# A change to a kernel

A Trainium2 kernel in Tile. Each change is traced through the code before it is run; then its result is given, and at the end why.

## The inputs

From the reference program:

~~~python
kernel_name = 'mk_recurrent_d2_jaxref_r8_4ca49e'
~~~

The reference program's inputs, by name, type and shape:

~~~text
L0_attn_x: float32 [2, 1024, 256]
L0_attn_W_Q: float32 [256, 256]
L0_attn_W_K: float32 [128, 256]
L0_attn_W_V: float32 [128, 256]
L0_attn_W_O: float32 [256, 256]
L0_ffn_lut: float32 [16]
L0_ffn_gate_idx: int32 [688, 256]
L0_ffn_up_idx: int32 [688, 256]
L0_ffn_down_idx: int32 [256, 688]
L1_attn_Wx: float32 [256, 256]
L1_attn_Ww: float32 [256, 256]
L1_attn_bw: float32 [256]
L1_attn_Wk: float32 [256, 256]
L1_attn_Wv: float32 [256, 256]
L1_attn_Wr: float32 [256, 256]
L1_attn_Wout: float32 [256, 256]
L1_attn_gamma: float32 [256]
L1_attn_beta: float32 [256]
L1_ffn_gate_w: float32 [8, 256]
L1_ffn_expert_gate: float32 [8, 176, 256]
L1_ffn_expert_up: float32 [8, 176, 256]
L1_ffn_expert_down: float32 [8, 256, 176]
L1_ffn_shared_gate: float32 [352, 256]
L1_ffn_shared_up: float32 [352, 256]
L1_ffn_shared_down: float32 [256, 352]
~~~

## The kernel

This version passes the check below. Parts that the changes do not touch are left out, as marked.

~~~python
import math
from contextlib import ExitStack
import numpy as np
import concourse.bass as bass
import concourse.tile as tile
from concourse import mybir
from concourse.bass import ts
from concourse._compat import with_exitstack
F32 = mybir.dt.float32
I32 = mybir.dt.int32
AF = mybir.ActivationFunctionType
ALU = mybir.AluOpType
AX = mybir.AxisListType
P = 128
B = 2
S = 1024
NT = B * S
NTC = NT // P
CPB = S // P
E = 256
KC = E // P
NBLK = NT // 512
BC = 512 // P
EPS = 1e-5
HD = 16
KV = 8
SLOT = 32
NQT = 4
HS = 24
INTER = 688
LUT = 16
F0 = [(i * P, min(P, INTER - i * P)) for i in range((INTER + P - 1) // P)]
NF0 = len(F0)
NLEV = 7
NE = 8
EI = 176
EXP_CH = NE * EI
SH_CH = 2 * EI
MOE_CH = EXP_CH + SH_CH
F1 = [(i * P, min(P, MOE_CH - i * P)) for i in range((MOE_CH + P - 1) // P)]
NF1 = len(F1)
NFE = EXP_CH // P
C_ID, C_SEL, C_LEV, C_ST = 0, P, 2 * P, 2 * P + 8 * P
C_PRIO = C_ST + P
C_ALL = C_PRIO + NE
@with_exitstack
def two_layer_kernel(
    ctx: ExitStack,
    tc: tile.TileContext,
    x_d,
    wqkv_d,
    wo_d,
    rope_d,
    lut_d,
    idx_d,
    w1_d,
    gb_d,
# ... lines 58 to 66 left out
):
    nc = tc.nc
    pers = ctx.enter_context(tc.tile_pool(name="pers", bufs=1))
    big = ctx.enter_context(tc.tile_pool(name="big", bufs=3, space=bass.MemoryType.PSUM))
    acc = ctx.enter_context(tc.tile_pool(name="acc", bufs=2, space=bass.MemoryType.PSUM))
    def bank2(name):
        return big.tile([P, 2, 512], F32, tag="big", name=name)
    def bank1(name):
        return acc.tile([P, 512], F32, tag="acc", name=name)
    xs = pers.tile([P, NTC, E], F32, name="xs")
    x_v = x_d.rearrange("(c p) e -> p c e", p=P)
    for n in range(NBLK):
        nc.sync.dma_start(xs[:, ts(n, BC), :], x_v[:, ts(n, BC), :])
    cst = pers.tile([P, C_ALL], F32, name="cst")
    nc.gpsimd.dma_start(cst, cst_d)
    ident = cst[:, C_ID : C_ID + P]
    densel = cst[:, C_SEL : C_SEL + P]
    levels = cst[:, C_LEV : C_LEV + 8 * P]
    after = cst[:, C_ST : C_ST + P]
    prio = cst[:, C_PRIO : C_PRIO + NE]
    epst = pers.tile([P, 1], F32, name="epst")
    nc.vector.memset(epst, EPS)
    onet = pers.tile([P, 1], F32, name="onet")
    nc.vector.memset(onet, 1.0)
    xnT = pers.tile([P, KC, NT], F32, name="xnT")
    s_sb = pers.tile([P, NTC, E], F32, name="s_sb")
    small = ctx.enter_context(tc.tile_pool(name="small", bufs=2))
    def row_stats(mv, src, name):
        st = small.tile([P, 6], F32, tag="bst", name=f"bst_{name}", bufs=4)
        nc.vector.bn_stats(st, src)
        nc.vector.bn_aggr(mv, st)
    def inv_std(mv, n, name):
        sd = small.tile([P, NTC], F32, tag="sd", name=f"sd_{name}")
        nc.scalar.activation(sd[:, :n], mv[:, :n, 1], AF.Sqrt, bias=epst)
        rstd = small.tile([P, NTC], F32, tag="rstd", name=f"rstd_{name}")
        nc.vector.reciprocal(rstd[:, :n], sd[:, :n])
        return rstd
    def norm_stats(rows, name):
        mv = small.tile([P, NTC, 2], F32, tag="mv", name=f"mv_{name}")
        for k, src in enumerate(rows):
            row_stats(mv[:, k, :], src, f"{name}_{k}")
        return mv, inv_std(mv, len(rows), name)
    def normalize(out, src, mv, rstd, k):
        nc.vector.tensor_scalar(
            out, src, mv[:, k, 0:1], rstd[:, k : k + 1], ALU.subtract, ALU.mult
        )
    def transpose_block(srcs, name):
        ps = bank2(name)
        for kc in range(KC):
            for k, s in enumerate(srcs):
                nc.tensor.transpose(ps[:, kc, ts(k, P)], s[:, ts(kc, P)], ident)
        return ps
    with tc.tile_pool(name="ffw", bufs=1) as ffw:
        wlut = ffw.tile([P, 2 * KC * INTER + NF0 * E], F32, name="wlut")
        wg0 = wlut[:, 0 : KC * INTER].rearrange("p (k f) -> p k f", k=KC)
        wu0 = wlut[:, KC * INTER : 2 * KC * INTER].rearrange("p (k f) -> p k f", k=KC)
        wd0 = wlut[:, 2 * KC * INTER :].rearrange("p (k f) -> p k f", k=NF0)
        with tc.tile_pool(name="att", bufs=1) as att, tc.tile_pool(
            name="att2", bufs=2
        ) as att2:
            wqkv = att.tile([P, KC, 512], F32, name="wqkv")
            nc.scalar.dma_start(wqkv, wqkv_d)
            rope = att.tile([P, 2, CPB, 8], F32, name="rope")
            nc.scalar.dma_start(rope, rope_d)
            lut = att.tile([P, LUT], F32, name="lut")
            nc.gpsimd.dma_start(lut, lut_d)
            wo = att.tile([P, NQT, E], F32, name="wo")
            nc.gpsimd.dma_start(wo, wo_d)
            for n in range(NBLK):
                tcs = list(range(n * BC, (n + 1) * BC))
                mv, rstd = norm_stats([xs[:, t, :] for t in tcs], f"a{n}")
                rows = []
                for k, t in enumerate(tcs):
                    xn = att2.tile([P, E], F32, tag="xn", name=f"xn0_{t}", bufs=4)
                    normalize(xn, xs[:, t, :], mv, rstd, k)
                    rows.append(xn)
                ps = transpose_block(rows, f"xnTp_{n}")
                nc.scalar.copy(xnT[:, :, ts(n, 512)], ps)
            LSTEP = wlut.shape[1] // 16
            codes = {}
            def decode(piece, j):
                at = slice(piece * LSTEP, (piece + 1) * LSTEP)
                if j == 0:
                    codes[piece] = att2.tile([P, LSTEP], I32, tag="idx", name=f"idx_{piece}")
                    nc.sync.dma_start(codes[piece], idx_d[:, at])
                dst = wlut[:, at]
                if j:
                    dst = att2.tile([P, LSTEP], F32, tag="pick", name=f"pick_{piece}_{j}")
                nc.vector.tensor_scalar(
                    dst, codes[piece], float(j), lut[:, j : j + 1], ALU.is_equal, ALU.mult
                )
                if j:
                    nc.gpsimd.tensor_tensor(wlut[:, at], wlut[:, at], dst, ALU.add)
            vpad = att.tile([P, NTC, KV, SLOT], F32, name="vpad")
            nc.gpsimd.memset(vpad, 0.0)
            nc.gpsimd.memset(vpad[:, :, :, HD : HD + 1], 1.0)
            knat = []
            for k in range(2):
                kn = att.tile([P, KV, SLOT], F32, name=f"knat{k}")
                nc.gpsimd.memset(kn, 0.0)
                nc.gpsimd.memset(kn[:, :, HD : HD + 1], -1.0)
                knat.append(kn)
            def prepare(b):
                qn = att2.tile([P, CPB, 2 * KV, SLOT], F32, tag="qn", name=f"qn_{b}")
                nc.gpsimd.memset(qn, 0.0)
                kT = att2.tile([P, 2, S], F32, tag="kT", name=f"kT_{b}")
                for c in range(CPB):
                    t = b * CPB + c
                    ps = bank1(f"qkv_{t}")
                    for kc in range(KC):
                        nc.tensor.matmul(
                            ps,
                            xnT[:, kc, ts(t, P)],
                            wqkv[:, kc, :],
                            start=(kc == 0),
                            stop=(kc == KC - 1),
                        )
                    nc.scalar.copy(
                        vpad[:, t, :, 0:HD],
                        ps[:, 384:512].rearrange("p (k d) -> p k d", d=HD),
                    )
                    qk = ps[:, 0:384].rearrange("p (h d) -> p h d", d=8)
                    cs = att2.tile([P, 2, HS, 8], F32, tag="cs", name=f"cs_{t}")
                    sn = att2.tile([P, 2, HS, 8], F32, tag="sn", name=f"sn_{t}")
                    for dst, which in ((cs, 0), (sn, 1)):
                        nc.vector.tensor_tensor(
                            dst.rearrange("p a h d -> p (a h) d"),
                            qk,
                            rope[:, which, c : c + 1, :].to_broadcast([P, 2 * HS, 8]),
                            ALU.mult,
                        )
                    kn = knat[c % 2]
                    for dst, hs in (
                        (qn[:, c, :, :], slice(0, 2 * KV)),
                        (kn, slice(2 * KV, HS)),
                    ):
                        nc.gpsimd.tensor_tensor(
                            dst[:, :, 0:8], cs[:, 0, hs, :], sn[:, 1, hs, :], ALU.subtract
                        )
                        nc.gpsimd.tensor_tensor(
                            dst[:, :, 8:16], cs[:, 1, hs, :], sn[:, 0, hs, :], ALU.add
                        )
                    pk = bank1(f"kTp_{t}")
                    for j in range(2):
                        nc.tensor.transpose(pk[:, ts(j, P)], kn[:, ts(j, 4), :], ident)
                    nc.scalar.copy(
                        kT[:, :, ts(c, P)], pk[:, 0:256].rearrange("p (j s) -> p j s", j=2)
                    )
                return qn, kT
            groups = [(b, T) for b in range(B) for T in range(NQT)]
            qns, kTs, ctxs = {}, {}, {}
            def turn_queries(g, tag):
                b, T = groups[g]
                ps = bank2(f"{tag}p_{g}")
                for c in range(CPB):
                    nc.tensor.transpose(
                        ps[:, c // 4, ts(c % 4, P)], qns[b][:, c, ts(T, 4), :], ident
                    )
                qT = att2.tile([P, 2, 512], F32, tag=tag, name=f"{tag}_{g}")
                nc.scalar.copy(qT, ps)
                return qT
            def find_max(g, qT, u):
                b, T = groups[g]
                c, i = divmod(u, 4)
                at = slice(SLOT * i, SLOT * (i + 1))
                ps = bank2(f"mx_{g}_{u}")
                for h in range(2):
                    nc.tensor.matmul(
                        ps[:, h, :],
                        qT[at, c // 4, ts(c % 4, P)],
                        kTs[b][at, T // 2, ts(h, 512)],
                        start=True,
                        stop=True,
                    )
                nc.vector.tensor_reduce(
                    qns[b][:, c, 4 * T + i, HD : HD + 1], ps, AX.XY, ALU.max
                )
            def weigh(g, qT, u):
                b, T = groups[g]
                h, c, pair = u // 16, (u // 2) % 8, u % 2
                ps = bank2(f"sc_{g}_{u}")
                for k in range(2):
                    i = 2 * pair + k
                    at = slice(SLOT * i, SLOT * (i + 1))
                    nc.tensor.matmul(
                        ps[:, k, :],
                        kTs[b][at, T // 2, ts(c, P)],
                        qT[at, h, :],
                        start=True,
                        stop=True,
                    )
                e = att2.tile([P, 2, 512], F32, tag="e", name=f"e_{g}_{u}")
                nc.scalar.activation(e, ps, AF.Exp, scale=1.0 / math.sqrt(E))
                return e
            def gather(g, u, e, cx):
                b, T = groups[g]
                c, pair = (u // 2) % 8, u % 2
                for k in range(2):
                    i = 2 * pair + k
                    nc.tensor.matmul(
                        cx[SLOT * i : SLOT * (i + 1), :],
                        vpad[:, b * CPB + c, 4 * (T // 2) + i, :],
                        e[:, k, :],
                        start=(c == 0),
                        stop=(c == CPB - 1),
                    )
            def finish(g, h, cx):
                b, T = groups[g]
                cs = att2.tile([P, 512], F32, tag="cxs", name=f"cxs_{g}_{h}", bufs=1)
                nc.vector.tensor_copy(cs, cx)
                pd = bank1(f"den_{g}_{h}")
                nc.tensor.matmul(pd, densel, cs, start=True, stop=True)
                rd = att2.tile([P, 512], F32, tag="rd", name=f"rd_{g}_{h}", bufs=1)
                nc.vector.reciprocal(rd, pd)
                nc.gpsimd.tensor_tensor(ctxs[b][:, T, ts(h, 512)], cs, rd, ALU.mult)
            def project(b):
                for c in range(CPB):
                    t = b * CPB + c
                    ps = bank1(f"so_{t}")
                    for T in range(NQT):
                        nc.tensor.matmul(
                            ps[:, 0:E],
                            ctxs[b][:, T, ts(c, P)],
                            wo[:, T, :],
                            start=(T == 0),
                            stop=(T == NQT - 1),
                        )
                    nc.scalar.copy(s_sb[:, t, :], ps[:, 0:E])
            qns[0], kTs[0] = prepare(0)
            before = turn_queries(0, "qTa")
            for u in range(32):
                find_max(0, before, u)
            qns[1], kTs[1] = prepare(1)
            for g in range(len(groups)):
                b, T = groups[g]
                if T == 0:
                    ctxs[b] = att.tile([P, NQT, S], F32, tag="ctx", name=f"ctx_{b}")
                qT = turn_queries(g, "qTb")
                ahead = g + 1 < len(groups)
                if ahead:
                    before = turn_queries(g + 1, "qTa")
                last = None
                cx = None
                for u in range(32):
                    e = weigh(g, qT, u)
                    if ahead:
                        find_max(g + 1, before, u)
                    if last is not None:
                        gather(g, u - 1, last, cx)
                        if u == 16:
                            finish(g, 0, cx)
                    if u % 16 == 0:
                        cx = bank1(f"cx_{g}_{u // 16}")
                    last = e
                    decode(2 * g + u // 16, u % 16)
                gather(g, 31, last, cx)
                finish(g, 1, cx)
                if T == NQT - 1:
                    project(b)
        with tc.tile_pool(name="ff0", bufs=2) as ff0:
            for n in range(NBLK):
                hT = ff0.tile([P, NF0, 512], F32, tag="hT", name=f"h0_{n}")
                for f, (lo, sz) in enumerate(F0):
                    ps = bank2(f"gu0_{n}_{f}")
                    for which, w in ((0, wg0), (1, wu0)):
                        for kc in range(KC):
                            nc.tensor.matmul(
                                ps[:sz, which, :],
                                w[:, kc, lo : lo + sz],
                                xnT[:, kc, ts(n, 512)],
                                start=(kc == 0),
                                stop=(kc == KC - 1),
                            )
                    sg = ff0.tile([P, 512], F32, tag="sg", name=f"sg0_{n}_{f}")
                    nc.scalar.activation(sg[:sz], ps[:sz, 0, :], AF.Silu)
                    nc.vector.tensor_tensor(hT[:sz, f, :], sg[:sz], ps[:sz, 1, :], ALU.mult)
                for k in range(BC):
                    t = n * BC + k
# ... lines 345 to 353 left out
                    g = ff0.tile([P, E], F32, tag="g", name=f"g0_{t}")
                    nc.scalar.activation(g, po[:, 0:E], AF.Silu)
                    sgt = ff0.tile([P, E], F32, tag="sgt", name=f"sgt0_{t}")
                    nc.gpsimd.tensor_tensor(sgt, s_sb[:, t, :], g, ALU.mult)
                    nc.gpsimd.tensor_tensor(xs[:, t, :], xs[:, t, :], sgt, ALU.add)
    moe = ctx.enter_context(tc.tile_pool(name="moe", bufs=1))
    wg1 = moe.tile([P, KC, MOE_CH], F32, name="wg1")
    wu1 = moe.tile([P, KC, MOE_CH], F32, name="wu1")
    esel = moe.tile([NE, EXP_CH], F32, name="esel")
    comb = moe.tile([P, NTC, NE], F32, name="comb")
    with tc.tile_pool(name="rec", bufs=1) as rec, tc.tile_pool(name="rec2", bufs=2) as rec2:
        gate = rec.tile([P, KC, NE], F32, name="gate")
        nc.sync.dma_start(gate, gate_d)
        gb = rec.tile([P, 2, KC], F32, name="gb")
        nc.sync.dma_start(gb, gb_d)
        w1 = rec.tile([P, KC, 6, E], F32, name="w1")
        nc.sync.dma_start(w1, w1_d)
        bw = rec.tile([P, E], F32, name="bw")
        nc.sync.dma_start(bw, bw_d)
        msk = rec.tile([P, NLEV, P], I32, name="msk")
# ... lines 374 to 377 left out
        def normed(t, name):
            xn = rec2.tile([P, E], F32, tag="xn", name=name, bufs=4)
            normalize(xn, xs[:, t, :], mva, ra, t)
            return xn
        mva, ra = norm_stats([xs[:, t, :] for t in range(NTC)], "b")
        mvb = small.tile([P, NTC, 2], F32, tag="mvb", name="mvb", bufs=1)
# ... lines 384 to 401 left out
        RS = [P, NTC, NE]
        def wide(ap):
            return ap.unsqueeze(2).to_broadcast(RS)
        def rt(name, shape=RS):
            return rec.tile(shape, F32, name=name)
# ... lines 407 to 416 left out
        tops, hots = [], []
# ... lines 418 to 437 left out
        def block(n):
            rows, tcs = [], list(range(n * BC, (n + 1) * BC))
            for t in tcs:
                xn = normed(t, f"xn1b_{t}")
                x2 = rec2.tile([P, E], F32, tag="x2", name=f"x2_{t}", bufs=4)
# ... lines 443 to 445 left out
            x2T = rec.tile([P, KC, 512], F32, tag="x2T", name=f"x2T_{n}")
            for kc in range(KC):
# ... lines 448 to 454 left out
                )
            def project_T(which, name):
                pp = bank2(name)
                for m in range(KC):
                    for kc in range(KC):
                        nc.tensor.matmul(
                            pp[:, m, :],
                            w1[:, kc, which, ts(m, P)],
                            x2T[:, kc, :],
                            start=(kc == 0),
                            stop=(kc == KC - 1),
                        )
                return pp
            wxT = rec.tile([P, KC, 512], F32, tag="tmp", name=f"wxT_{n}")
            nc.vector.tensor_copy(wxT, project_T(0, f"wxp_{n}"))
            rT = rec2.tile([P, KC, 512], F32, tag="rT", name=f"rT_{n}")
            nc.scalar.activation(rT, project_T(1, f"rp_{n}"), AF.Sigmoid)
            kT = rec2.tile([P, KC, 512], F32, tag="kT1", name=f"kT1_{n}")
            nc.vector.tensor_copy(kT, project_T(2, f"kp_{n}"))
            kv = rec2.tile([P, BC, 2 * E], F32, tag="kv", name=f"kv_{n}")
            z = rec2.tile([P, BC, E], F32, tag="z", name=f"z_{n}")
# ... lines 476 to 495 left out
            az = rec.tile([P, BC, E], F32, tag="tmp", name=f"az_{n}")
# ... lines 497 to 501 left out
        st, blocks = [], {}
        for b in range(B):
            s = rec.tile([P, 2, P], F32, name=f"state{b}")
            nc.gpsimd.memset(s, 0.0)
            st.append(s)
        for c in range(CPB):
            for b in range(B):
# ... lines 509 to 515 left out
                for m in range(2):
# ... lines 517 to 525 left out
                    d = rec2.tile([P, 8, P], F32, tag=f"dec{m}", name=f"d_{t}_{m}")
# ... lines 527 to 529 left out
                    k = rec2.tile([P, NLEV, P], F32, tag=f"kdec{m}", name=f"k_{t}_{m}")
# ... lines 531 to 536 left out
                    end = rec2.tile([P, 1], F32, tag=f"end{m}", name=f"end_{t}_{m}")
# ... lines 538 to 546 left out
                kend = rec2.tile([P, E], F32, tag="kend", name=f"ke_{t}")
                nc.scalar.activation(kend, pe[:, 0:E], AF.Exp, scale=-1.0)
                nc.gpsimd.tensor_tensor(kend, kend, kv[:, k4, 0:E], ALU.mult)
                w = rec2.tile([P, 2, 2, P], F32, tag="w", name=f"w_{t}")
# ... lines 551 to 595 left out
                yT = rec2.tile([P, 2, P], F32, tag="yT", name=f"yT_{t}")
# ... lines 597 to 623 left out
    with tc.tile_pool(name="ff1", bufs=2) as ff1:
        out_v = out_d.rearrange("(c p) e -> p c e", p=P)
        wd1 = ff1.tile([P, NF1, E], F32, name="wd1", bufs=1)
        nc.sync.dma_start(wd1, wd_d)
        for n in range(NBLK):
            combT = ff1.tile([NE, 512], F32, tag="combT", name=f"combT_{n}")
# ... lines 630 to 635 left out
            hT = ff1.tile([P, NF1, 512], F32, tag="hT1", name=f"h1_{n}")
            for f, (lo, sz) in enumerate(F1):
# ... lines 638 to 647 left out
                sg = ff1.tile([P, 512], F32, tag="sg1", name=f"sg1_{n}_{f}")
# ... lines 649 to 660 left out
            for k in range(BC):
# ... lines 662 to 671 left out
                g = ff1.tile([P, E], F32, tag="g1", name=f"g1_{t}")
                nc.scalar.activation(g, po[:, 0:E], AF.Silu)
                nc.gpsimd.tensor_tensor(g, s_sb[:, t, :], g, ALU.mult)
                o = ff1.tile([P, E], F32, tag="o", name=f"o_{t}")
                nc.gpsimd.tensor_tensor(o, xs[:, t, :], g, ALU.add)
                nc.sync.dma_start(out_v[:, t, :], o)
def _chunks(w, n):
    return np.ascontiguousarray(w.reshape((n, P) + w.shape[1:]).swapaxes(0, 1))
def _qkv_rows():
    q = np.empty((2, 2 * KV, 8), np.int64)
    k = np.empty((2, KV, 8), np.int64)
    for half in range(2):
# ... lines 684 to 692 left out
    return q, k, v
def _constants():
    f = np.float32
    pos = np.arange(S, dtype=f)
    freq = f(1.0) / np.power(f(10000.0), np.arange(0, 8, dtype=f) * f(2.0) / f(HD))
    ang = (pos[:, None] * freq[None, :]).astype(f)
    rope = np.stack([_chunks(np.cos(ang).astype(f), CPB), _chunks(np.sin(ang).astype(f), CPB)], 1)
# ... lines 700 to 715 left out
    cst[:, C_PRIO:] = np.arange(NE, 0, -1)
    esel = np.zeros((NE, EXP_CH), f)
    esel[np.arange(EXP_CH) // EI, np.arange(EXP_CH)] = 1.0
    return rope, cst, esel, msk
def _arrays(i):
    rq, rk, rv = _qkv_rows()
    wq, wk, wv = i["L0_attn_W_Q"], i["L0_attn_W_K"], i["L0_attn_W_V"]
    qk = np.concatenate([wq[rq], wk[rk]], axis=1).reshape(384, E)
    wqkv = np.concatenate([qk, wv[rv].reshape(P, E)], axis=0).T
    wo = np.zeros((P, NQT, E), np.float32)
    for T in range(NQT):
        for s in range(4):
            head = (4 * (T // 2) + s) * 2 + T % 2
            wo[SLOT * s : SLOT * s + HD, T, :] = i["L0_attn_W_O"][:, head * HD : (head + 1) * HD].T
    down = np.zeros((NF0 * P, E), i["L0_ffn_down_idx"].dtype)
    down[:INTER] = i["L0_ffn_down_idx"].T
    idx = np.concatenate(
        [
            _chunks(i["L0_ffn_gate_idx"].T, KC).reshape(P, -1),
            _chunks(i["L0_ffn_up_idx"].T, KC).reshape(P, -1),
            _chunks(down, NF0).reshape(P, -1),
        ],
        axis=1,
    )
    w1 = np.stack([i[f"L1_attn_{n}"] for n in ("Wx", "Wr", "Wk", "Wv", "Ww", "Wout")], axis=1)
    gb = np.stack([i["L1_attn_gamma"].reshape(KC, P).T, i["L1_attn_beta"].reshape(KC, P).T], 1)
    def rows(experts, shared):
        return np.concatenate([i[experts].reshape(EXP_CH, E), i[shared]], axis=0).T
    wd = np.zeros((NF1 * P, E), np.float32)
    wd[:EXP_CH] = i["L1_ffn_expert_down"].transpose(0, 2, 1).reshape(EXP_CH, E)
    wd[EXP_CH:MOE_CH] = i["L1_ffn_shared_down"].T
    rope, cst, esel, msk = _constants()
    arrays = {
        "x": i["L0_attn_x"].reshape(NT, E),
# ... lines 750 to 766 left out
def kernel(**inputs):
# ... lines 768 to 771 left out
    args = [
        nc.dram_tensor(n, a.shape, mybir.dt.from_np(a.dtype), kind="ExternalInput").ap()
        for n, a in arrays.items()
    ]
    out = nc.dram_tensor("out_x", (NT, E), F32, kind="ExternalOutput").ap()
# ... lines 777 to 781 left out
~~~

## The check

Each version is built for the chip and then run in the instruction-level simulator with its race detector on. The run must end, and the outputs must be finite and agree with the reference within bounds. A version can fail by a data race, a semaphore race, a deadlock, NaN or inf, wrong values, a read of memory that it has not written, or a refusal by the build. The simulator fills memory that was never written with NaN and refuses most reads of bytes that still belong to an earlier tile. Tile gives a tile its slot at its first write; tiles of one tag take their slots in the order in which the code first writes them, while other ready work may be reordered; a deadlock over slots is found when the kernel is built.

## Change 1, to the kernel above

~~~diff
--- before.py
+++ after.py
@@ -31,6 +31,7 @@
 LUT = 16
 F0 = [(i * P, min(P, INTER - i * P)) for i in range((INTER + P - 1) // P)]
 NF0 = len(F0)
+WLUT = 2 * KC * INTER + NF0 * E
 NLEV = 7
 NE = 8
 EI = 176
@@ -43,6 +44,309 @@
 C_ID, C_SEL, C_LEV, C_ST = 0, P, 2 * P, 2 * P + 8 * P
 C_PRIO = C_ST + P
 C_ALL = C_PRIO + NE
+def attention(nc, tc, xs, xnT, s_sb, wlut, ident, epst, wqkv_d, rope_d, lut_d, idx_d, wo_d):
+    with ExitStack() as st:
+        att = st.enter_context(tc.tile_pool(name="att", bufs=1))
+        att2 = st.enter_context(tc.tile_pool(name="att2", bufs=2))
+        psum = bass.MemoryType.PSUM
+        one = st.enter_context(tc.tile_pool(name="one", bufs=3, space=psum))
+        two = st.enter_context(tc.tile_pool(name="two", bufs=2, space=psum))
+        ctxp = st.enter_context(tc.tile_pool(name="ctxp", bufs=1, space=psum))
+        st.enter_context(tc.manual_schedule())
+        def bank(name):
+            return one.tile([P, 512], F32, tag="one", name=name)
+        wqkv = att.tile([P, KC, 512], F32, name="wqkv")
+        nc.scalar.dma_start(wqkv, wqkv_d)
+        rope = att.tile([P, 2, CPB, 8], F32, name="rope")
+        nc.scalar.dma_start(rope, rope_d)
+        lut = att.tile([P, LUT], F32, name="lut")
+        nc.gpsimd.dma_start(lut, lut_d)
+        wo = att.tile([P, KC, E], F32, name="wo")
+        nc.gpsimd.dma_start(wo, wo_d)
+        knat = []
+        for k in range(4):
+            kn = att.tile([P, KV, SLOT], F32, name=f"knat{k}")
+            nc.gpsimd.memset(kn, 0.0)
+            nc.gpsimd.memset(kn[:, :, HD : HD + 1], -1.0)
+            knat.append(kn)
+        qns, kTs = [], []
+        for b in range(B):
+            qns.append(att.tile([P, NQT, CPB, 4, SLOT], F32, name=f"qn{b}"))
+            kTs.append(att.tile([P, 2, S], F32, name=f"kT{b}"))
+        vpad = att.tile([P, NTC, KV, SLOT], F32, name="vpad")
+        nc.gpsimd.memset(qns[0], 0.0)
+        nc.gpsimd.memset(vpad[:, 0:CPB], 0.0)
+        nc.gpsimd.memset(vpad[:, 0:CPB, :, HD : HD + 1], 1.0)
+        nc.gpsimd.memset(qns[1], 0.0)
+        nc.gpsimd.memset(vpad[:, CPB:NTC], 0.0)
+        nc.gpsimd.memset(vpad[:, CPB:NTC, :, HD : HD + 1], 1.0)
+        mvs, rstds = [], []
+        def stats(b):
+            mv = att.tile([P, CPB, 2], F32, name=f"mv_a{b}")
+            for c in range(CPB):
+                bst = att2.tile([P, 6], F32, tag="bst", name=f"bst_a{b}_{c}", bufs=4)
+                nc.vector.bn_stats(bst, xs[:, b * CPB + c, :])
+                nc.vector.bn_aggr(mv[:, c, :], bst)
+            rstd = att.tile([P, CPB], F32, name=f"rstd_a{b}")
+            nc.scalar.activation(rstd, mv[:, :, 1], AF.Sqrt, bias=epst)
+            nc.vector.reciprocal(rstd, rstd)
+            mvs.append(mv)
+            rstds.append(rstd)
+        xns, rots = {}, {}
+        def norm(b, c):
+            t = b * CPB + c
+            xn = att2.tile([P, E], F32, tag="xn", name=f"xn0_{t}", bufs=4)
+            nc.vector.tensor_scalar(
+                xn, xs[:, t, :], mvs[b][:, c, 0:1], rstds[b][:, c : c + 1], ALU.subtract, ALU.mult
+            )
+            xns[t] = xn
+        def turn_x(b, c):
+            t = b * CPB + c
+            ps = bank(f"xnTp_{t}")
+            for kc in range(KC):
+                for k in range(2):
+                    nc.tensor.transpose(
+                        ps[:, (2 * kc + k) * P : (2 * kc + k + 1) * P], xns[t + k][:, ts(kc, P)], ident
+                    )
+            nc.scalar.copy(
+                xnT[:, :, t * P : (t + 2) * P], ps.rearrange("p (k s) -> p k s", k=KC)
+            )
+        def qkv(b, c):
+            t = b * CPB + c
+            ps = bank(f"qkv_{t}")
+            for kc in range(KC):
+                nc.tensor.matmul(
+                    ps, xnT[:, kc, ts(t, P)], wqkv[:, kc, :], start=(kc == 0), stop=(kc == KC - 1)
+                )
+            qk = ps[:, 0:384].rearrange("p (h d) -> p h d", d=8)
+            cs = att2.tile([P, 2, HS, 8], F32, tag="cs", name=f"cs_{t}", bufs=1)
+            sn = att2.tile([P, 2, HS, 8], F32, tag="sn", name=f"sn_{t}", bufs=1)
+            for dst, which in ((cs, 0), (sn, 1)):
+                nc.vector.tensor_tensor(
+                    dst.rearrange("p a h d -> p (a h) d"),
+                    qk,
+                    rope[:, which, c : c + 1, :].to_broadcast([P, 2 * HS, 8]),
+                    ALU.mult,
+                )
+            nc.scalar.copy(
+                vpad[:, t, :, 0:HD], ps[:, 384:512].rearrange("p (k d) -> p k d", d=HD)
+            )
+            kn = knat[c % 4]
+            for dst, hs in (
+                (kn, slice(2 * KV, HS)),
+                (qns[b][:, :, c], slice(0, 2 * KV)),
+            ):
+                def heads(a):
+                    return a if dst is kn else a.rearrange("p (t i) d -> p t i d", i=4)
+                nc.gpsimd.tensor_tensor(
+                    dst[..., 0:8], heads(cs[:, 0, hs, :]), heads(sn[:, 1, hs, :]), ALU.subtract
+                )
+                nc.gpsimd.tensor_tensor(
+                    dst[..., 8:16], heads(cs[:, 1, hs, :]), heads(sn[:, 0, hs, :]), ALU.add
+                )
+        def turn_k(b, c):
+            pk = bank(f"kTp_{b}_{c}")
+            pkv = pk.rearrange("p (j k s) -> p j k s", j=2, k=2)
+            for j in range(2):
+                for k in range(2):
+                    nc.tensor.transpose(
+                        pkv[:, j, k, :], knat[(c + k) % 4][:, ts(j, 4), :], ident
+                    )
+            nc.scalar.copy(
+                kTs[b][:, :, c * P : (c + 2) * P], pk.rearrange("p (j s) -> p j s", j=2)
+            )
+        LSTEP = WLUT // 8
+        codes = {}
+        def decode(piece, j):
+            at = slice(piece * LSTEP, (piece + 1) * LSTEP)
+            if j == 0:
+                codes[piece] = att2.tile([P, LSTEP], I32, tag="idx", name=f"idx_{piece}")
+                nc.sync.dma_start(codes[piece], idx_d[:, at])
+            dst = wlut[:, at]
+            if j:
+                dst = att2.tile([P, LSTEP], F32, tag="pick", name=f"pick_{piece}_{j}")
+            nc.vector.tensor_scalar(
+                dst, codes[piece], float(j), lut[:, j : j + 1], ALU.is_equal, ALU.mult
+            )
+            if j:
+                nc.gpsimd.tensor_tensor(wlut[:, at], wlut[:, at], dst, ALU.add)
+        GROUPS = B * NQT
+        UNITS = 16 * GROUPS
+        qTs, tops, es, cxs, cts, ctxs = {}, {}, {}, {}, {}, {}
+        def turn_q(g, h, tag):
+            b, T = divmod(g, NQT)
+            ps = bank(f"{tag}p_{g}_{h}")
+            for c in range(BC):
+                nc.tensor.transpose(ps[:, ts(c, P)], qns[b][:, T, BC * h + c], ident)
+            qT = att2.tile([P, 512], F32, tag=tag, name=f"{tag}_{g}_{h}")
+            nc.scalar.copy(qT, ps)
+            qTs[tag, g, h] = qT
+        def largest(n, pair):
+            g, u = divmod(n, 16)
+            b, T = divmod(g, NQT)
+            c, half = divmod(u, 2)
+            if half == 0 and pair == 0:
+                tops[g, c] = att2.tile([P, 2, 4], F32, tag="top", name=f"top_{g}_{c}", bufs=4)
+            ps = two.tile([P, 2, 512], F32, tag="two", name=f"mx_{n}_{pair}")
+            qT = qTs["qTa", g, c // BC]
+            for k in range(2):
+                i = 2 * pair + k
+                at = slice(SLOT * i, SLOT * (i + 1))
+                nc.tensor.matmul(
+                    ps[:, k, :],
+                    qT[at, ts(c % BC, P)],
+                    kTs[b][at, T // 2, ts(half, 512)],
+                    start=True,
+                    stop=True,
+                )
+            nc.vector.tensor_reduce(
+                tops[g, c][:, half, ts(pair, 2)], ps, AX.X, ALU.max
+            )
+            if half == 1 and pair == 1:
+                top = tops.pop((g, c))
+                nc.vector.tensor_tensor(
+                    qns[b][:, T, c, :, HD], top[:, 0, :], top[:, 1, :], ALU.max
+                )
+        def weigh(n, i):
+            g, u = divmod(n, 16)
+            b, T = divmod(g, NQT)
+            h, c = divmod(u, 8)
+            at = slice(SLOT * i, SLOT * (i + 1))
+            ps = bank(f"sc_{n}_{i}")
+            nc.tensor.matmul(
+                ps, kTs[b][at, T // 2, ts(c, P)], qTs["qTb", g, h][at, :], start=True, stop=True
+            )
+            e = att2.tile([P, 512], F32, tag="e", name=f"e_{n}_{i}", bufs=13)
+            nc.scalar.activation(e, ps, AF.Exp, scale=1.0 / math.sqrt(E))
+            es[n, i] = e
+        def gather(n):
+            if n < 0:
+                return
+            g, u = divmod(n, 16)
+            b, T = divmod(g, NQT)
+            h, c = divmod(u, 8)
+            if c == 0:
+                cxs[g, h] = ctxp.tile([P, 512], F32, tag="cx", name=f"cx_{g}_{h}")
+            for i in range(4):
+                nc.tensor.matmul(
+                    cxs[g, h][SLOT * i : SLOT * (i + 1), :],
+                    vpad[:, b * CPB + c, 4 * (T // 2) + i, :],
+                    es.pop((n, i)),
+                    start=(c == 0),
+                    stop=(c == CPB - 1),
+                )
+            if c == CPB - 1:
+                ct = att2.tile([P, 512], F32, tag="ct", name=f"ct_{g}_{h}", bufs=1)
+                nc.scalar.copy(ct, cxs.pop((g, h)))
+                cts[g, h] = ct
+        def divide(g, h):
+            b, T = divmod(g, NQT)
+            if b not in ctxs:
+                ctxs[b] = att.tile([P, CPB, E], F32, tag="ctx", name=f"ctx_{b}")
+            ps = bank(f"ctp_{g}_{h}")
+            ct = cts.pop((g, h))
+            for c in range(BC):
+                nc.tensor.transpose(ps[:, ts(c, P)], ct[:, ts(c, P)], ident)
+            psv = ps.rearrange("p (c i d) -> p c i d", c=BC, i=4)
+            rd = att2.tile([P, BC, 4, 1], F32, tag="rd", name=f"rd_{g}_{h}")
+            nc.vector.reciprocal(rd, psv[:, :, :, HD : HD + 1])
+            nc.vector.tensor_tensor(
+                ctxs[b][:, ts(h, BC), ts(T, 4 * HD)].rearrange("p c (i d) -> p c i d", i=4),
+                psv[:, :, :, 0:HD],
+                rd.to_broadcast([P, BC, 4, HD]),
+                ALU.mult,
+            )
+        def project(b, c):
+            t = b * CPB + c
+            ps = bank(f"cTp_{t}")
+            for kc in range(KC):
+                nc.tensor.transpose(ps[:, ts(kc, P)], ctxs[b][:, c, ts(kc, P)], ident)
+            cT = att2.tile([P, KC, P], F32, tag="cT", name=f"cT_{t}")
+            nc.scalar.copy(cT, ps[:, 0:E].rearrange("p (k s) -> p k s", k=KC))
+            po = bank(f"so_{t}")
+            for kc in range(KC):
+                nc.tensor.matmul(
+                    po[:, 0:E], cT[:, kc, :], wo[:, kc, :], start=(kc == 0), stop=(kc == KC - 1)
+                )
+            nc.scalar.copy(s_sb[:, t, :], po[:, 0:E])
+        AHEAD = 12
+        stats(0)
+        for c in range(0, CPB + 4, 2):
+            if c < CPB:
+                norm(0, c)
+                norm(0, c + 1)
+                turn_x(0, c)
+            if 2 <= c < CPB + 2:
+                qkv(0, c - 2)
+                qkv(0, c - 1)
+            if c >= 4:
+                turn_k(0, c - 4)
+        stats(1)
+        fill, proj = [], []
+        for c in range(0, CPB, 2):
+            fill += [
+                lambda c=c: (norm(1, c), norm(1, c + 1)),
+                lambda c=c: turn_x(1, c),
+                lambda c=c: qkv(1, c),
+                lambda c=c: qkv(1, c + 1),
+                None,
+                lambda c=c: turn_k(1, c),
+            ]
+        decodes = [(piece, j) for piece in range(8) for j in range(LUT)]
+        turn_q(0, 0, "qTa")
+        turn_q(0, 1, "qTa")
+        for n in range(AHEAD):
+            largest(n, 0)
+            largest(n, 1)
+            if n == AHEAD - 2:
+                turn_q(0, 0, "qTb")
+        for n in range(0, UNITS + 2, 2):
+            on = n < UNITS
+            a, m = n, n + AHEAD
+            ahead = m < UNITS
+            def top(k, pair):
+                if ahead:
+                    largest(m + k, pair)
+            def wt(k, i):
+                if on:
+                    weigh(a + k, i)
+            wt(0, 3)
+            top(0, 0)
+            wt(1, 2)
+            wt(1, 3)
+            top(1, 0)
+            for _ in range(3 if n % 4 else 2):
+                if decodes and on:
+                    decode(*decodes.pop(0))
+            wt(0, 2)
+            wt(1, 0)
+            if (n + 2) % 8 == 0 and n + 2 < UNITS:
+                turn_q((n + 2) // 16, (n + 2) // 8 % 2, "qTb")
+            if (m + 2) % 8 == 0 and m + 2 < UNITS:
+                turn_q((m + 2) // 16, (m + 2) // 8 % 2, "qTa")
+            gather(a - 2)
+            wt(1, 1)
+            top(0, 1)
+            wt(0, 0)
+            top(1, 1)
+            wt(0, 1)
+            gather(a - 1)
+            if fill:
+                f = fill.pop(0)
+                if f:
+                    f()
+            for f in proj[:2]:
+                f()
+            del proj[:2]
+            late = a - 6
+            if late > 0 and late % 8 == 0:
+                g, h = divmod(late // 8 - 1, 2)
+                divide(g, h)
+                if h == 1 and g % NQT == NQT - 1:
+                    proj += [lambda b=g // NQT, c=c: project(b, c) for c in range(CPB)]
+        divide(GROUPS - 1, 1)
+        for c in range(CPB):
+            project(B - 1, c)
 @with_exitstack
 def two_layer_kernel(
     ctx: ExitStack,
@@ -67,8 +371,6 @@
 ):
     nc = tc.nc
     pers = ctx.enter_context(tc.tile_pool(name="pers", bufs=1))
-    big = ctx.enter_context(tc.tile_pool(name="big", bufs=3, space=bass.MemoryType.PSUM))
-    acc = ctx.enter_context(tc.tile_pool(name="acc", bufs=2, space=bass.MemoryType.PSUM))
     def bank2(name):
         return big.tile([P, 2, 512], F32, tag="big", name=name)
     def bank1(name):
@@ -117,212 +419,15 @@
                 nc.tensor.transpose(ps[:, kc, ts(k, P)], s[:, ts(kc, P)], ident)
         return ps
     with tc.tile_pool(name="ffw", bufs=1) as ffw:
-        wlut = ffw.tile([P, 2 * KC * INTER + NF0 * E], F32, name="wlut")
+        wlut = ffw.tile([P, WLUT], F32, name="wlut")
         wg0 = wlut[:, 0 : KC * INTER].rearrange("p (k f) -> p k f", k=KC)
         wu0 = wlut[:, KC * INTER : 2 * KC * INTER].rearrange("p (k f) -> p k f", k=KC)
         wd0 = wlut[:, 2 * KC * INTER :].rearrange("p (k f) -> p k f", k=NF0)
-        with tc.tile_pool(name="att", bufs=1) as att, tc.tile_pool(
-            name="att2", bufs=2
-        ) as att2:
-            wqkv = att.tile([P, KC, 512], F32, name="wqkv")
-            nc.scalar.dma_start(wqkv, wqkv_d)
-            rope = att.tile([P, 2, CPB, 8], F32, name="rope")
-            nc.scalar.dma_start(rope, rope_d)
-            lut = att.tile([P, LUT], F32, name="lut")
-            nc.gpsimd.dma_start(lut, lut_d)
-            wo = att.tile([P, NQT, E], F32, name="wo")
-            nc.gpsimd.dma_start(wo, wo_d)
-            for n in range(NBLK):
-                tcs = list(range(n * BC, (n + 1) * BC))
-                mv, rstd = norm_stats([xs[:, t, :] for t in tcs], f"a{n}")
-                rows = []
-                for k, t in enumerate(tcs):
-                    xn = att2.tile([P, E], F32, tag="xn", name=f"xn0_{t}", bufs=4)
-                    normalize(xn, xs[:, t, :], mv, rstd, k)
-                    rows.append(xn)
-                ps = transpose_block(rows, f"xnTp_{n}")
-                nc.scalar.copy(xnT[:, :, ts(n, 512)], ps)
-            LSTEP = wlut.shape[1] // 16
-            codes = {}
-            def decode(piece, j):
-                at = slice(piece * LSTEP, (piece + 1) * LSTEP)
-                if j == 0:
-                    codes[piece] = att2.tile([P, LSTEP], I32, tag="idx", name=f"idx_{piece}")
-                    nc.sync.dma_start(codes[piece], idx_d[:, at])
-                dst = wlut[:, at]
-                if j:
-                    dst = att2.tile([P, LSTEP], F32, tag="pick", name=f"pick_{piece}_{j}")
-                nc.vector.tensor_scalar(
-                    dst, codes[piece], float(j), lut[:, j : j + 1], ALU.is_equal, ALU.mult
-                )
-                if j:
-                    nc.gpsimd.tensor_tensor(wlut[:, at], wlut[:, at], dst, ALU.add)
-            vpad = att.tile([P, NTC, KV, SLOT], F32, name="vpad")
-            nc.gpsimd.memset(vpad, 0.0)
-            nc.gpsimd.memset(vpad[:, :, :, HD : HD + 1], 1.0)
-            knat = []
-            for k in range(2):
-                kn = att.tile([P, KV, SLOT], F32, name=f"knat{k}")
-                nc.gpsimd.memset(kn, 0.0)
-                nc.gpsimd.memset(kn[:, :, HD : HD + 1], -1.0)
-                knat.append(kn)
-            def prepare(b):
-                qn = att2.tile([P, CPB, 2 * KV, SLOT], F32, tag="qn", name=f"qn_{b}")
-                nc.gpsimd.memset(qn, 0.0)
-                kT = att2.tile([P, 2, S], F32, tag="kT", name=f"kT_{b}")
-                for c in range(CPB):
-                    t = b * CPB + c
-                    ps = bank1(f"qkv_{t}")
-                    for kc in range(KC):
-                        nc.tensor.matmul(
-                            ps,
-                            xnT[:, kc, ts(t, P)],
-                            wqkv[:, kc, :],
-                            start=(kc == 0),
-                            stop=(kc == KC - 1),
-                        )
-                    nc.scalar.copy(
-                        vpad[:, t, :, 0:HD],
-                        ps[:, 384:512].rearrange("p (k d) -> p k d", d=HD),
-                    )
-                    qk = ps[:, 0:384].rearrange("p (h d) -> p h d", d=8)
-                    cs = att2.tile([P, 2, HS, 8], F32, tag="cs", name=f"cs_{t}")
-                    sn = att2.tile([P, 2, HS, 8], F32, tag="sn", name=f"sn_{t}")
-                    for dst, which in ((cs, 0), (sn, 1)):
-                        nc.vector.tensor_tensor(
-                            dst.rearrange("p a h d -> p (a h) d"),
-                            qk,
-                            rope[:, which, c : c + 1, :].to_broadcast([P, 2 * HS, 8]),
-                            ALU.mult,
-                        )
-                    kn = knat[c % 2]
-                    for dst, hs in (
-                        (qn[:, c, :, :], slice(0, 2 * KV)),
-                        (kn, slice(2 * KV, HS)),
-                    ):
-                        nc.gpsimd.tensor_tensor(
-                            dst[:, :, 0:8], cs[:, 0, hs, :], sn[:, 1, hs, :], ALU.subtract
-                        )
-                        nc.gpsimd.tensor_tensor(
-                            dst[:, :, 8:16], cs[:, 1, hs, :], sn[:, 0, hs, :], ALU.add
-                        )
-                    pk = bank1(f"kTp_{t}")
-                    for j in range(2):
-                        nc.tensor.transpose(pk[:, ts(j, P)], kn[:, ts(j, 4), :], ident)
-                    nc.scalar.copy(
-                        kT[:, :, ts(c, P)], pk[:, 0:256].rearrange("p (j s) -> p j s", j=2)
-                    )
-                return qn, kT
-            groups = [(b, T) for b in range(B) for T in range(NQT)]
-            qns, kTs, ctxs = {}, {}, {}
-            def turn_queries(g, tag):
-                b, T = groups[g]
-                ps = bank2(f"{tag}p_{g}")
-                for c in range(CPB):
-                    nc.tensor.transpose(
-                        ps[:, c // 4, ts(c % 4, P)], qns[b][:, c, ts(T, 4), :], ident
-                    )
-                qT = att2.tile([P, 2, 512], F32, tag=tag, name=f"{tag}_{g}")
-                nc.scalar.copy(qT, ps)
-                return qT
-            def find_max(g, qT, u):
-                b, T = groups[g]
-                c, i = divmod(u, 4)
-                at = slice(SLOT * i, SLOT * (i + 1))
-                ps = bank2(f"mx_{g}_{u}")
-                for h in range(2):
-                    nc.tensor.matmul(
-                        ps[:, h, :],
-                        qT[at, c // 4, ts(c % 4, P)],
-                        kTs[b][at, T // 2, ts(h, 512)],
-                        start=True,
-                        stop=True,
-                    )
-                nc.vector.tensor_reduce(
-                    qns[b][:, c, 4 * T + i, HD : HD + 1], ps, AX.XY, ALU.max
-                )
-            def weigh(g, qT, u):
-                b, T = groups[g]
-                h, c, pair = u // 16, (u // 2) % 8, u % 2
-                ps = bank2(f"sc_{g}_{u}")
-                for k in range(2):
-                    i = 2 * pair + k
-                    at = slice(SLOT * i, SLOT * (i + 1))
-                    nc.tensor.matmul(
-                        ps[:, k, :],
-                        kTs[b][at, T // 2, ts(c, P)],
-                        qT[at, h, :],
-                        start=True,
-                        stop=True,
-                    )
-                e = att2.tile([P, 2, 512], F32, tag="e", name=f"e_{g}_{u}")
-                nc.scalar.activation(e, ps, AF.Exp, scale=1.0 / math.sqrt(E))
-                return e
-            def gather(g, u, e, cx):
-                b, T = groups[g]
-                c, pair = (u // 2) % 8, u % 2
-                for k in range(2):
-                    i = 2 * pair + k
-                    nc.tensor.matmul(
-                        cx[SLOT * i : SLOT * (i + 1), :],
-                        vpad[:, b * CPB + c, 4 * (T // 2) + i, :],
-                        e[:, k, :],
-                        start=(c == 0),
-                        stop=(c == CPB - 1),
-                    )
-            def finish(g, h, cx):
-                b, T = groups[g]
-                cs = att2.tile([P, 512], F32, tag="cxs", name=f"cxs_{g}_{h}", bufs=1)
-                nc.vector.tensor_copy(cs, cx)
-                pd = bank1(f"den_{g}_{h}")
-                nc.tensor.matmul(pd, densel, cs, start=True, stop=True)
-                rd = att2.tile([P, 512], F32, tag="rd", name=f"rd_{g}_{h}", bufs=1)
-                nc.vector.reciprocal(rd, pd)
-                nc.gpsimd.tensor_tensor(ctxs[b][:, T, ts(h, 512)], cs, rd, ALU.mult)
-            def project(b):
-                for c in range(CPB):
-                    t = b * CPB + c
-                    ps = bank1(f"so_{t}")
-                    for T in range(NQT):
-                        nc.tensor.matmul(
-                            ps[:, 0:E],
-                            ctxs[b][:, T, ts(c, P)],
-                            wo[:, T, :],
-                            start=(T == 0),
-                            stop=(T == NQT - 1),
-                        )
-                    nc.scalar.copy(s_sb[:, t, :], ps[:, 0:E])
-            qns[0], kTs[0] = prepare(0)
-            before = turn_queries(0, "qTa")
-            for u in range(32):
-                find_max(0, before, u)
-            qns[1], kTs[1] = prepare(1)
-            for g in range(len(groups)):
-                b, T = groups[g]
-                if T == 0:
-                    ctxs[b] = att.tile([P, NQT, S], F32, tag="ctx", name=f"ctx_{b}")
-                qT = turn_queries(g, "qTb")
-                ahead = g + 1 < len(groups)
-                if ahead:
-                    before = turn_queries(g + 1, "qTa")
-                last = None
-                cx = None
-                for u in range(32):
-                    e = weigh(g, qT, u)
-                    if ahead:
-                        find_max(g + 1, before, u)
-                    if last is not None:
-                        gather(g, u - 1, last, cx)
-                        if u == 16:
-                            finish(g, 0, cx)
-                    if u % 16 == 0:
-                        cx = bank1(f"cx_{g}_{u // 16}")
-                    last = e
-                    decode(2 * g + u // 16, u % 16)
-                gather(g, 31, last, cx)
-                finish(g, 1, cx)
-                if T == NQT - 1:
-                    project(b)
+        attention(
+            nc, tc, xs, xnT, s_sb, wlut, ident, epst, wqkv_d, rope_d, lut_d, idx_d, wo_d
+        )
+        big = ctx.enter_context(tc.tile_pool(name="big", bufs=3, space=bass.MemoryType.PSUM))
+        acc = ctx.enter_context(tc.tile_pool(name="acc", bufs=2, space=bass.MemoryType.PSUM))
         with tc.tile_pool(name="ff0", bufs=2) as ff0:
             for n in range(NBLK):
                 hT = ff0.tile([P, NF0, 512], F32, tag="hT", name=f"h0_{n}")
@@ -722,11 +827,10 @@
     wq, wk, wv = i["L0_attn_W_Q"], i["L0_attn_W_K"], i["L0_attn_W_V"]
     qk = np.concatenate([wq[rq], wk[rk]], axis=1).reshape(384, E)
     wqkv = np.concatenate([qk, wv[rv].reshape(P, E)], axis=0).T
-    wo = np.zeros((P, NQT, E), np.float32)
-    for T in range(NQT):
-        for s in range(4):
-            head = (4 * (T // 2) + s) * 2 + T % 2
-            wo[SLOT * s : SLOT * s + HD, T, :] = i["L0_attn_W_O"][:, head * HD : (head + 1) * HD].T
+    rows = [
+        ((4 * (T // 2) + s) * 2 + T % 2) * HD + d for T in range(NQT) for s in range(4) for d in range(HD)
+    ]
+    wo = _chunks(i["L0_attn_W_O"][:, rows].T, KC)
     down = np.zeros((NF0 * P, E), i["L0_ffn_down_idx"].dtype)
     down[:INTER] = i["L0_ffn_down_idx"].T
     idx = np.concatenate(
~~~

### Trace

1. The hunks, in order.
   - `WLUT` is added as a constant.
   - `attention(...)` is new. It has SBUF pools `att` and `att2`, PSUM pools `one` (3), `two` (2) and `ctxp` (1), and runs under `tc.manual_schedule()`. It redoes QKV, maxima, exponentials, gather, divide, projection and decode.
   - `big` and `acc` move from the function head to after `attention`.
   - The old attention body goes and `wlut` is sized by `WLUT`.
   - `_arrays` packs `wo` as `_chunks(..., KC)` instead of padded slots.

2. PSUM. `one` holds 3 x 2 KiB, `two` holds 2 x 4 KiB and `ctxp` holds 2 KiB: 3 + 4 + 1 = 8 banks. The `ExitStack` closes them before `big` (6 banks) and `acc` (2) open. `bank1` and `bank2` close over names that are assigned before their first call in `ff0`. `big` outlives `ffw`, but `ffw` is in SBUF; whether pool nesting across memories is checked does not show.

3. SBUF, bytes per partition, tiles padded to 32.
   - pers: 3 x 16384 + 5664 + 64 = 54880. small: 128+128+128+256+128 = 768. ffw: 17152.
   - att: wqkv 4096, rope 512, lut 64, wo 2048, knat 4096, qn 32768, kT 16384, vpad 16384, mv and rstd 192, ctx 8192. Sum 84736.
   - att2: bst 128, xn 4096, cs and sn 3072, idx 4288, pick 4288, qTa 4096, qTb 4096, top 128, e 26624, ct 2048, rd 128, cT 2048. Sum 55040.
   - Total 212576. The Trainium skill's SBUF page gives about 208 KiB usable, which is 212992. It fits, but with only a few hundred bytes left. The old version summed to 208736. Tight, and a small hidden allocation could matter.

4. Start of batch 0. `for c in range(0, CPB + 4, 2)`: c=0 does norm 0,1 and turn_x(0). c=2 does norm 2,3, turn_x(2), qkv 0,1. c=4 does qkv 2,3 (knat 2,3), then turn_k(0) reads knat 0,1. c=6 has qkv 4,5 rewrite knat 0,1 after that read. c=10 does turn_k(6). `xn` has 4 slots with at most 2 live. Each `turn_x` bank is (kc, k, s), and `"p (k s)"` with k=2 gives [P,2,256], matching `xnT[:, :, t*P:(t+2)*P]`. The K transpose matches in the same way.

5. Batch 1 comes from `fill`, 4 x 6 = 24 entries, one per iteration, so the last runs at n=46. Its first use is `turn_q(4, 0, "qTa")`, where m+2=64, m=62, n=50. kT1 is first read by `largest(64)` at n=52. Everything precedes.

6. Is the max column read at the right value? `qTa` must see 0 and `qTb` the max. `turn_q(0,*,"qTa")` runs before any `largest`. `qTb` (0,0) is turned after `largest(10)`, and it needs units 0..7. In the loop, turning the half that starts at n+2 needs units up to n+9; units up to n+11 ended in the preceding iteration. At n=6, (0,1) needs 8..15 and 16..17 are done. `qTa` for a half is turned at m, before unit m+2 is issued. Each closes.

7. Slots of `qTa`. At m=14 `turn_q(1,0)` takes the slot of (0,0), last read by unit 7, while units 14 and 15 use (0,1). `qTb` at n=14 takes the slot of (0,0), last read by weigh unit 7. Two slots suffice.

8. Maxima. With m even, the order is `top(0,0)`, `top(1,0)`, `top(0,1)`, `top(1,1)`. The `top` tile is made at half 0, pair 0. The pop at half 1, pair 1 is the last of the four, so all 8 values are written by then. `AX.X` on [P,2,512] gives [P,2], and the destination `ts(pair, 2)` has 2 columns.

9. Slots of `e`, `bufs=13`. Entering an iteration, units a-2 and a-1 hold 8. Five weighs make 13. `gather(a - 2)` frees 4, three more make 12, and `gather(a - 1)` leaves 8. Does the fourteenth tile wait for a later reader? Numbering the previous iteration's tiles 0..7, gather(a-2) frees 0, 3, 6 and 7. A strict rotation would want tile 1, the (a-1,2) tile, for the second of the last three, and its reader comes later. Slot allocation takes from a free pool, so any of the four freed slots serves. The peak of 13 is met exactly.

10. `cx` with one bank. gather(8k+7) ends with `nc.scalar.copy(ct, ...)`, and gather(8k+8) writes the next tile after it. The ACT operations in front depend only on earlier matmuls, so no cycle forms. Each i writes 32 partitions, one quadrant. The PSUM page of the Trainium skill bounds a start flag to bank x quadrants, so four groups in the bank do not disturb each other, and all 128 partitions are written.

11. `ct` with one slot. It is written at a=8k+8, read by `divide` at a=8k+14 (late=8k+8, index k), and rewritten at a=8k+16. For k=14 the divide is at a=126. k=15 is written at n=128 and divided after the loop.

12. `ctx` with one slot. Batch 0 is complete at a=70 (k=7), which queues 8 projections. They run at 72, 74, 76 and 78, two each. `divide(4,0)` at a=78 first writes ctx_1. Is that before the last read? No: `for f in proj[:2]` stands above the `late` block, so project(0,6) and (0,7) are traced first. T = 0..3 and h = 0,1 cover all of ctx.

13. Divide. Row 32i+16 of `ct` is the sum, because `vpad` has 1.0 there. After the transpose it is `psv[..., HD]`, and the reciprocal shape [P,4,4,1] agrees. The multiply has one PSUM input, within the skill's limit. Free dimensions are at most 3.

14. Projection. ctx column T*64+16s+d is head (4(T//2)+s)*2+T%2, element d; `rows` lists the same order and `_chunks` puts feature kc*128+p at [p, kc]. The later `def rows` rebinds the name after use. The rest of `_arrays` is partly left out.

15. RoPE. `qns[b][:, :, c]` is [P,4,4,32], and `heads` splits 16 heads as (t, i), i=4, the 4T+i order as before. Both operands are in SBUF, so GpSimd is legal. Three free dimensions fit the 3-D pattern that the skill's Vector pages name for this instruction.

16. Decode. WLUT is 4288 and LSTEP 536, exactly 8 pieces. 128 calls at 2 or 3 per iteration over 64 iterations (160 places) all run. `idx` and `pick` have 2 slots each and consumption is in order.

17. Exits. `range(0, 130, 2)` makes n=128 gather 126 and 127 with weighing off. `s_sb` gets batch 0 in the loop and batch 1 at the end.

18. Nothing found fails. The riskiest new access is the first write of ctx_1, closed by the `proj` loop standing before `divide` at a=78. Among the remaining doubts are the few hundred bytes of space and the exact 13 slots of `e`. The forecast is that the build accepts it and the values agree.

Verdict before the run: it passes the check (chance of passing: 80 in 100).

### Result

The version passed the check. It also gave the right result on a Trainium2 chip.

## Why change 1 passed

A near version deadlocked:

~~~text
DeadlockException: Deadlock detected!
Tile ctx_1_3423 (needed by I-3431, InstTensorTensor from kernel.py::253) is waiting for a slot of tag 'ctx' of pool 'att' (bufs=1); all of that tag's slots are held by ctx_0_979.
Tile mx_90_1_3481 (needed by I-3482, InstMatmult from kernel.py::195) is waiting for a slot of tag 'two' of pool 'two' (bufs=2); all of that tag's slots are held by mx_90_0_3437, mx_91_0_3449.
If the tiles on a line above must be live at the same time, raise bufs= for their tag or give some of them another tag.
  line 879, in kernel: with tile.TileContext(nc) as tc:
~~~

From that version to this one (the hunks that bear on the fault; 5 others are left out):

~~~diff
--- before.py
+++ after.py
@@ -283,5 +283,5 @@
                 turn_k(0, c - 4)
         stats(1)
-        fill = []
+        fill, proj = [], []
         for c in range(0, CPB, 2):
             fill += [
@@ -336,14 +336,16 @@
                 if f:
                     f()
-            done = a - 2
-            if done > 0 and done % 8 == 0:
-                g, h = divmod(done // 8 - 1, 2)
-                fill.insert(0, lambda g=g, h=h: divide(g, h))
+            for f in proj[:2]:
+                f()
+            del proj[:2]
+            late = a - 6
+            if late > 0 and late % 8 == 0:
+                g, h = divmod(late // 8 - 1, 2)
+                divide(g, h)
                 if h == 1 and g % NQT == NQT - 1:
-                    fill += [lambda b=g // NQT, c=c: project(b, c) for c in range(CPB)]
-        divide(GROUPS - 1, 1) if cts else None
-        for f in fill:
-            if f:
-                f()
+                    proj += [lambda b=g // NQT, c=c: project(b, c) for c in range(CPB)]
+        divide(GROUPS - 1, 1)
+        for c in range(CPB):
+            project(B - 1, c)
 @with_exitstack
 def two_layer_kernel(
~~~

The easiest place to break is the single slot of tag `ctx`. `divide(4, 0)` first writes `ctx_1`; here every `project(0, c)` is traced before it, and `manual_schedule()` is taken to keep the written order on each engine.

Here `late = a - 6` puts `divide(3, 1)` at a=70. `for f in proj[:2]` then runs the eight projections at a=72, 74, 76 and 78, and it stands above the `divide` that a=78 reaches. So the last read of `ctx_0` precedes the first write of `ctx_1`.

The near version popped one `fill` entry per iteration. It put each divide but the last in front with `fill.insert(0, ...)` and appended the projections of batch 0. `divide(3, 1)` ran at 68, projections 0 to 2 at 70, 72 and 74, and `divide(4, 0)` at 76, with five projections still queued.

The message names exactly that: `ctx_1_3423`, needed by I-3431, waits on `ctx_0_979`. The second line is a=78, where m=90. `mx_90_0` and `mx_91_0` hold both slots, likely because their reductions stand behind I-3431 on VectorE. The matmul for `mx_90_1` then blocks TensorE ahead of the projections that would free `ctx_0`.

The deciding rule, that a one-slot tag must not have its old tile's last reader held, directly or through another engine's queue, behind the new tile's blocked first writer, comes from the message and the code.

The trace in hindsight. The forecast was right. Step 12 decided it, and its values recount correctly: a=70, projections at 72 to 78, first write at 78. Step 3 has one false number: "The old version summed to 208736". With the step's own padding to 32, `idx` and `pick` take 1088 bytes per slot, which gives 208800. The new total of 212576 recounts correctly.

The pass settles the space doubt and the pool nesting left open in step 2. It also shows that 13 slots of `e` were enough, as step 9 counted. It does not by itself tell a free pool from a strict rotation. Step 15's link from the 3-D pattern to this GpSimd operation is an inference. Step 14 rests partly on left-out lines of `_arrays`.

To carry over. When a hand-ordered schedule defers readers of a `bufs=1` tile through a queue, list the iteration of each deferred reader and of the next tile's first write. Check that entries inserted at the front of the queue cannot overtake those readers.
